# Prologue rework in the attention and MoE kernel: earlier load and statistics of the second batch, and more TensorE filler matmuls in the opening turns

A Trainium2 kernel in raw Bass, reviewed for correctness before it was run.

## The reference

~~~python
import numpy as np
import jax
import jax.numpy as jnp
def _softmax(x, axis=-1):
    return jax.nn.softmax(x, axis=axis)
def _gelu(x):
    return jax.nn.gelu(x, approximate=True)
def _silu(x):
    return jax.nn.silu(x)
def _sigmoid(x):
    return jax.nn.sigmoid(x)
def _layernorm(x, axis=-1, eps=1e-05):
    m = jnp.mean(x, axis=axis, keepdims=True)
    v = jnp.var(x, axis=axis, keepdims=True)
    return (x - m) / jnp.sqrt(v + eps)
def _scatter_add(tgt, idx, src, axis=0):
    return tgt.at[idx].add(src)
def _segment_sum(src, seg, n):
    return jax.ops.segment_sum(src, seg, n)
kernel_name = 'mk_xattn_ffn_d1_seqx_r8_9993b8'
def setup_inputs(seed: int=0):
    np.random.seed(seed)
    _w = jnp.asarray
    def _rec_inputs():
        import jax
        import jax.numpy as jnp
        _rk = jax.random.key(seed)
        x = -0.0002928 + 1 * jax.random.normal(jax.random.fold_in(_rk, 1), (8, 256, 128), jnp.float32)
        _lenS = 256 - jax.random.randint(jax.random.fold_in(_rk, 7), (8,), 0, max(1, 256 // 4) + 1, jnp.int32)
        _lenS2 = 256 - jax.random.randint(jax.random.fold_in(_rk, 8), (8,), 0, max(1, 256 // 4) + 1, jnp.int32)
        _ctx_512P = jax.random.normal(jax.random.fold_in(_rk, 11), (8, 16, 64), jnp.float32)
        _ctx_512c = jax.random.dirichlet(jax.random.fold_in(_rk, 511), 0.3 * jnp.ones((16,), jnp.float32), (8, 256))
        _ctx_512t = jnp.einsum('bsk,bkd->bsd', _ctx_512c, _ctx_512P)
        _ctx_512t = _ctx_512t * jax.lax.rsqrt(jnp.mean(jnp.square(_ctx_512t)) + 1e-12) * 0.953939
        ctx_512 = 0.00222621 + 0.99962 * (_ctx_512t + 0.3 * jax.random.normal(jax.random.fold_in(_rk, 611), (8, 256, 64), jnp.float32))
        return (x, ctx_512)
    x, ctx_512 = _rec_inputs()
    def _L0_xattn_setup():
        import jax, jax.numpy as jnp
        import numpy as np
        B, T, TC, C, CC, H = (2, 256, 64, 128, 64, 16)
        D = C // H
        def _heads(t):
            b, l, _ = t.shape
            return t.reshape(b, l, H, D).transpose(0, 2, 1, 3)
        key = jax.random.key(seed)
        ks = jax.random.split(key, 18)
        w = lambda k, i, o: jax.random.normal(k, (i, o), jnp.float32) / np.sqrt(i).astype(np.float32)
        return {'x': jax.random.normal(ks[0], (B, T, C), jnp.float32), 'cross_input': jax.random.normal(ks[1], (B, TC, CC), jnp.float32), 'Wk': w(ks[2], C, C), 'bk': jnp.zeros((C,), jnp.float32), 'Wq': w(ks[3], C, C), 'bq': jnp.zeros((C,), jnp.float32), 'Wv': w(ks[4], C, C), 'bv': jnp.zeros((C,), jnp.float32), 'Wck': w(ks[5], CC, C), 'bck': jnp.zeros((C,), jnp.float32), 'Wcq': w(ks[6], C, C), 'bcq': jnp.zeros((C,), jnp.float32), 'Wcv': w(ks[7], CC, C), 'bcv': jnp.zeros((C,), jnp.float32), 'Wp': w(ks[8], C, C), 'bp': jnp.zeros((C,), jnp.float32)}
    _L0_xattn_all = _L0_xattn_setup()
    _L0_xattn_in = {k: v for k, v in _L0_xattn_all.items() if k in ('Wk', 'bk', 'Wq', 'bq', 'Wv', 'bv', 'Wck', 'bck', 'Wcq', 'bcq', 'Wcv', 'bcv', 'Wp', 'bp')}
    del _L0_xattn_all
    def _L0_ffn_setup():
        import jax, jax.numpy as jnp
        import numpy as np
        N_EXPERTS = 8
        TOP_K = 2
        D_MODEL = 128
        HIDDEN = 512
        ROUTED_H = 128
        BATCH, SEQ = (2, 512)
        key = jax.random.key(seed)
        ks = jax.random.split(key, 8)
        std = 0.02
        return {'x': jax.random.normal(ks[0], (BATCH, SEQ, D_MODEL), dtype=jnp.float32), 'w12': std * jax.random.normal(ks[1], (N_EXPERTS, 2 * ROUTED_H, D_MODEL), dtype=jnp.float32), 'w3': std * jax.random.normal(ks[2], (N_EXPERTS, D_MODEL, ROUTED_H), dtype=jnp.float32), 'shared_w1': std * jax.random.normal(ks[3], (HIDDEN, D_MODEL), dtype=jnp.float32), 'shared_w2': std * jax.random.normal(ks[4], (HIDDEN, D_MODEL), dtype=jnp.float32), 'shared_w3': std * jax.random.normal(ks[5], (D_MODEL, HIDDEN), dtype=jnp.float32), 'router_w': std * jax.random.normal(ks[6], (N_EXPERTS, D_MODEL), dtype=jnp.float32), 'expert_bias': jnp.zeros((N_EXPERTS,), dtype=jnp.float32)}
    _L0_ffn_all = _L0_ffn_setup()
    _L0_ffn_in = {k: v for k, v in _L0_ffn_all.items() if k in ('w12', 'w3', 'shared_w1', 'shared_w2', 'shared_w3', 'router_w', 'expert_bias')}
    del _L0_ffn_all
    return {'x': x, 'ctx_512': ctx_512, 'L0_xattn_Wk': _L0_xattn_in['Wk'], 'L0_xattn_bk': _L0_xattn_in['bk'], 'L0_xattn_Wq': _L0_xattn_in['Wq'], 'L0_xattn_bq': _L0_xattn_in['bq'], 'L0_xattn_Wv': _L0_xattn_in['Wv'], 'L0_xattn_bv': _L0_xattn_in['bv'], 'L0_xattn_Wck': _L0_xattn_in['Wck'], 'L0_xattn_bck': _L0_xattn_in['bck'], 'L0_xattn_Wcq': _L0_xattn_in['Wcq'], 'L0_xattn_bcq': _L0_xattn_in['bcq'], 'L0_xattn_Wcv': _L0_xattn_in['Wcv'], 'L0_xattn_bcv': _L0_xattn_in['bcv'], 'L0_xattn_Wp': _L0_xattn_in['Wp'], 'L0_xattn_bp': _L0_xattn_in['bp'], 'L0_ffn_w12': _L0_ffn_in['w12'], 'L0_ffn_w3': _L0_ffn_in['w3'], 'L0_ffn_shared_w1': _L0_ffn_in['shared_w1'], 'L0_ffn_shared_w2': _L0_ffn_in['shared_w2'], 'L0_ffn_shared_w3': _L0_ffn_in['shared_w3'], 'L0_ffn_router_w': _L0_ffn_in['router_w'], 'L0_ffn_expert_bias': _L0_ffn_in['expert_bias']}
def reference(x, ctx_512, L0_xattn_Wk, L0_xattn_bk, L0_xattn_Wq, L0_xattn_bq, L0_xattn_Wv, L0_xattn_bv, L0_xattn_Wck, L0_xattn_bck, L0_xattn_Wcq, L0_xattn_bcq, L0_xattn_Wcv, L0_xattn_bcv, L0_xattn_Wp, L0_xattn_bp, L0_ffn_w12, L0_ffn_w3, L0_ffn_shared_w1, L0_ffn_shared_w2, L0_ffn_shared_w3, L0_ffn_router_w, L0_ffn_expert_bias):
    import jax
    import jax.numpy as jnp
    def _L0_xattn_ref(x, cross_input, Wk, bk, Wq, bq, Wv, bv, Wck, bck, Wcq, bcq, Wcv, bcv, Wp, bp):
        import jax, jax.numpy as jnp
        import numpy as np
        B, T, TC, C, CC, H = (2, 256, 64, 128, 64, 16)
        D = C // H
        def _heads(t):
            b, l, _ = t.shape
            return t.reshape(b, l, H, D).transpose(0, 2, 1, 3)
        scale = np.float32(1.0 / np.sqrt(D))
        q = _heads(x @ Wq + bq)
        k = _heads(x @ Wk + bk)
        v = _heads(x @ Wv + bv)
        att = jnp.einsum('bhqd,bhkd->bhqk', q, k) * scale
        causal = jnp.tril(jnp.ones((T, T), bool))
        att = jnp.where(causal[None, None], att, -jnp.inf)
        y = jnp.einsum('bhqk,bhkd->bhqd', jax.nn.softmax(att, axis=-1), v)
        qc = _heads(x @ Wcq + bcq)
        kc = _heads(cross_input @ Wck + bck)
        vc = _heads(cross_input @ Wcv + bcv)
        attc = jnp.einsum('bhqd,bhkd->bhqk', qc, kc) * scale
        y = y + jnp.einsum('bhqk,bhkd->bhqd', jax.nn.softmax(attc, axis=-1), vc)
        y = y.transpose(0, 2, 1, 3).reshape(x.shape[0], T, C)
        return y @ Wp + bp
    def _L0_ffn_ref(x, w12, w3, shared_w1, shared_w2, shared_w3, router_w, expert_bias):
        import jax, jax.numpy as jnp
        import numpy as np
        N_EXPERTS = 8
        TOP_K = 2
        D_MODEL = 128
        HIDDEN = 512
        ROUTED_H = 128
        BATCH, SEQ = (2, 512)
        b, s, d = x.shape
        xf = x.reshape(-1, d)
        shared = jax.nn.silu(xf @ shared_w1.T) * (xf @ shared_w2.T) @ shared_w3.T
        scores = jax.nn.sigmoid(xf @ router_w.T)
        _, top_idx = jax.lax.top_k(scores + expert_bias, TOP_K)
        mask = jax.nn.one_hot(top_idx, N_EXPERTS, dtype=xf.dtype).sum(axis=-2)
        gates = scores * mask
        h12 = jnp.einsum('td,ehd->teh', xf, w12)
        h1, h2 = jnp.split(h12, 2, axis=-1)
        h = jax.nn.silu(h1) * h2 * gates[:, :, None]
        routed = jnp.einsum('teh,edh->td', h, w3)
        return (shared + routed).reshape(b, s, d)
    x = x + _L0_xattn_ref(_layernorm(x, axis=-1), ctx_512, L0_xattn_Wk, L0_xattn_bk, L0_xattn_Wq, L0_xattn_bq, L0_xattn_Wv, L0_xattn_bv, L0_xattn_Wck, L0_xattn_bck, L0_xattn_Wcq, L0_xattn_bcq, L0_xattn_Wcv, L0_xattn_bcv, L0_xattn_Wp, L0_xattn_bp)
    x = x + _L0_ffn_ref(_layernorm(x, axis=-1), L0_ffn_w12, L0_ffn_w3, L0_ffn_shared_w1, L0_ffn_shared_w2, L0_ffn_shared_w3, L0_ffn_router_w, L0_ffn_expert_bias)
    return x
_drawn_inputs = setup_inputs
def setup_inputs(seed=0):
    import zlib
    import numpy as np
    out = dict(_drawn_inputs(seed))
    spreads = {'L0_xattn_bk': (0.0, 0.8),
     'L0_xattn_bq': (0.0, 0.454),
     'L0_xattn_bv': (0.0, 0.1),
     'L0_xattn_bck': (0.0, 0.8),
     'L0_xattn_bcq': (0.0, 0.39),
     'L0_xattn_bcv': (0.0, 0.1),
     'L0_xattn_bp': (0.0, 0.1),
     'L0_ffn_expert_bias': (0.0, 0.8)}
    factors = {'L0_ffn_w12': 8.0,
     'L0_ffn_w3': 8.0,
     'L0_ffn_shared_w1': 5.61,
     'L0_ffn_shared_w2': 5.551,
     'L0_ffn_shared_w3': 5.577,
     'L0_ffn_router_w': 8.0}
    for name, (base, spread) in spreads.items():
        noise = np.random.default_rng([zlib.crc32(name.encode()), seed]).standard_normal(out[name].shape)
        drawn = base * np.exp(spread * noise) if base else spread * noise
        out[name] = jnp.asarray(drawn.astype(out[name].dtype))
    for name, factor in factors.items():
        out[name] = (out[name] * factor).astype(out[name].dtype)
    return out
~~~

## The kernel before

This version passed the check below.

Parts that the change does not touch are left out, as marked.

~~~python
from contextlib import ExitStack
import concourse.bass as bass
from concourse import mybir
ALU = mybir.AluOpType
ACT = mybir.ActivationFunctionType
AX_X = mybir.AxisListType.X
F32 = mybir.dt.float32
F32R = mybir.dt.float32r
BF16 = mybir.dt.bfloat16
P = 128
B, T, C = 8, 256, 128
CC = 64
H, D = 16, 8
NT = T // P
GH = 4
NG = H // GH
UNITS = 2 * NG
QUAD = P // GH
EXPERTS, HID, SHARED = 8, 128, 512
CHUNKS = SHARED // HID + EXPERTS
PAIRS = CHUNKS // 2
SHARED_PAIRS = SHARED // HID // 2
SCALE = float(D) ** -0.5
EPS = 1e-5
MASKED = -1e30
COPIES = 3
ONE = COPIES
SLOTS = UNITS
# ... lines 29 to 38 left out
EARLY = [("xT", 1), ("tokens3", -1), ("yT", -1), ("vc", 0), None, ("v", 1), ("qkc", 1), ("tokens0", 0)]
LATE = [("tokens2", -1), ("qk", 1), ("out", -1), ("x2T", -1), ("cT", 1), ("route", -1), None, ("tokens1", 0)]
C_USES = [use for s in range(SLOTS)
          for use in (EARLY[s], LATE[s]) if use]
FIRST_USES = [name for name, off in C_USES if off == 1]
Y_USES = [use for s in range(SLOTS)
          for use in ((f"shift{shift_of(s)[0]}", shift_of(s)[1]), (f"value{values_of(s)[0]}", values_of(s)[1]))]
LAST_PAIRS = ([(p, -2) for p in sorted(pair_of(s)[0] for s in range(SLOTS) if pair_of(s) and pair_of(s)[1] == -2)]
              + [(p, -1) for p in range(PAIRS)])
DRAIN = ([("values", 0), ("act", 0), ("h2", 0), ("mul", 0), ("bank_c", "tokens2"), ("h1", 1), ("bank_c", "tokens3"),
# ... lines 49 to 55 left out
SETS = 3
WARM_EXP, WARM_MAX, FIRST_WARM = {3: 1, 4: 2}, {}, 1
class Turn:
    def __init__(self, eng, t, loop):
        self.eng, self.t, self.loop, self.known = eng, t, loop, {}
    def has(self, off):
        return self.loop or 0 <= self.t + off < B
    def at(self, t):
        return not self.loop and self.t == t
    def n(self, off, part=1, of=1):
        if not self.loop:
            return of * (self.t + off) + part
        key = (of, of * off + part)
        if key not in self.known:
            self.known[key] = self.eng.snap(self.t * of + (of * off + part))
        return self.known[key]
    def users_before(self, uses, name):
        at = [u[0] for u in uses].index(name)
        found, wrapped = [], False
        for back in range(1, 2 * len(uses)):
            turns, i = divmod(at - back, len(uses))
            off = uses[i][1] + turns
            if self.has(off) and not self.at(-1) or self.at(-1) and turns == 0 and uses[i][1] == 1:
                wrapped = wrapped or (not found and turns < 0)
                found.append((uses[i][0], off))
        return found, wrapped
def wait(eng, sem, n):
    if not isinstance(n, int) or n > 0:
        eng.wait_ge(sem, n)
def wait_apart(eng, sem, n, passed):
    wait(eng, sem, n)
    eng.sem_inc(passed, 1)
def turns(eng, one_turn, drain=None, first=None):
# ... lines 89 to 94 left out
    with eng.Fori(2, B - 2) as t:
        one_turn(Turn(eng, t, True))
    for t in (B - 2, B - 1):
        one_turn(Turn(eng, t, False))
# ... lines 99 to 103 left out
def attention_moe_program(nc, x, ctx_in, Wk, bk, Wq, bq, Wv, bv, Wck, bck, Wcq, bcq, Wcv, bcv, Wp, bp,
                          w12, w3, shared_w1, shared_w2, shared_w3, router_w, expert_bias, out):
    with ExitStack() as stack:
        def sb(name, shape, dt=F32):
            return stack.enter_context(nc.sbuf_tensor(name, shape, dt))
        def sem(name):
            return stack.enter_context(nc.semaphore(name))
# ... lines 111 to 138 left out
        w3T = sb("w3T", [P, CHUNKS, C])
        xin = sb("xin", [P, NT, C])
        stats1 = sb("stats1", [P, NT, 6])
        mv1 = sb("mv1", [P, NT, 2])
        var1 = sb("var1", [P, NT])
        rstd1 = sb("rstd1", [P, NT])
        xn = sb("xn", [P, NT, C])
        xT = sb("xT", [P, 2, T], F32R)
        cin = sb("cin", [P, NT, C])
# ... lines 148 to 179 left out
        S = stack.enter_context(nc.psum_tensor("S", [P, GH, 512], F32))
        A = stack.enter_context(nc.psum_tensor("A", [P, 512], F32))
        Bk = stack.enter_context(nc.psum_tensor("Bk", [P, 512], F32))
        Cb = stack.enter_context(nc.psum_tensor("Cb", [P, 512], F32))
        Y = stack.enter_context(nc.psum_tensor("Y", [P, T], F32))
        pair_banks = [(A[:, :], Bk[:, :])] + [(S[:, 2 * k, :], S[:, 2 * k + 1, :]) for k in range(SETS - 1)]
        w_qk_in = sem("w_qk_in")
        w_attn_in = sem("w_attn_in")
        bias_nat_in = sem("bias_nat_in")
        w_bias_in = sem("w_bias_in")
        w_ffn_in = sem("w_ffn_in")
        consts = sem("consts")
        w_split = sem("w_split")
        consts_dve = sem("consts_dve")
        perm_ready = sem("perm_ready")
        bias_ps = sem("bias_ps")
# ... lines 196 to 201 left out
        pool_passed = sem("pool_passed")
        x_in = sem("x_in")
        c_in = sem("c_in")
        xres_in = sem("xres_in")
# ... lines 206 to 219 left out
        SUM_STEPS = [1] * SHARED_PAIRS + [2 * NT] * (PAIRS - SHARED_PAIRS)
        masked = [sem(f"masked{u}") for u in range(NG)]
        ln1 = sem("ln1")
        rstd1_ready = sem("rstd1_ready")
        xT_ps, xT_hi, xT_lo = sem("xT_ps"), sem("xT_hi"), sem("xT_lo")
        cT_ps, cT_hi, cT_lo = sem("cT_ps"), sem("cT_hi"), sem("cT_lo")
# ... lines 226 to 249 left out
        def wait_bank(eng, turn, uses, free, name):
            found, wrapped = turn.users_before(uses, name)
            if uses is C_USES and turn.at(-1):
                found = found[1:2]
            elif uses is C_USES and turn.at(0) and wrapped:
                found = found[0:2]
            else:
                found = found[0:1]
            for before, off in found:
                s, part, of = free[before]
                wait(eng, s, turn.n(off, part, of))
        def bank_of(turn, name):
            return A if turn.at(-1) and FIRST_USES.index(name) % 2 else Cb
        def kept(u):
            return 3 * P if u < NG else 4 * P
        RAW_BANKS = PAIRS + CHUNKS // 4
        N_CONSTS = 7
        def raw_banks(turn, s):
            if turn.at(0):
                return [s] if s < SLOTS - 1 else []
            return [SLOTS - 1 + s] if turn.at(1) and SLOTS - 1 + s < RAW_BANKS else []
        block = stack.enter_context(nc.Block())
        @block.sync
        def _(sp):
            def load_x(b):
                sp.dma_start(xin[:, :, :], x[b].rearrange("(t p) c -> p t c", p=P)).then_inc(x_in, 16)
            def load_c(b):
                sp.dma_start(cin[:, :, 0:CC], ctx_in[b].rearrange("(t p) c -> p t c", p=P)).then_inc(c_in, 16)
            load_x(0)
            for i, w in enumerate((Wq, Wk)):
                sp.dma_start(wx[:, i, :], w).then_inc(w_qk_in, 16)
            load_c(0)
            for i, w in enumerate((Wcq, Wv)):
                sp.dma_start(wx[:, 2 + i, :], w).then_inc(w_attn_in, 16)
            for i, w in enumerate((Wck, Wcv)):
                sp.dma_start(wc[:, i, :], w).then_inc(w_attn_in, 16)
            sp.dma_start(wp[:, :], Wp).then_inc(w_ffn_in, 16)
            sp.dma_start(router_raw[:, :], router_w).then_inc(w_ffn_in, 16)
            for j, w in enumerate((shared_w1, shared_w2)):
                for c in range(2):
                    sp.dma_start(w12_raw[:, 0:SHARED_PAIRS, j, c],
                                 w.rearrange("(a c p) i -> c p a i", p=P, c=2)[c]).then_inc(w_ffn_in, 16)
            for j in range(2):
                for c in range(2):
                    sp.dma_start(w12_raw[:, SHARED_PAIRS:PAIRS, j, c],
                                 w12.rearrange("(a c) (j p) i -> j c p a i", p=P, c=2)[j, c]).then_inc(w_ffn_in, 16)
            sp.dma_start(w3_raw[:, 0:SHARED // HID, :],
                         shared_w3.rearrange("d (c h) -> d c h", h=HID)).then_inc(w_ffn_in, 16)
            sp.dma_start(w3_raw[:, SHARED // HID:CHUNKS, :], w3.rearrange("e d h -> d e h")).then_inc(w_ffn_in, 16)
            def place(turn, u):
                if not turn.has(1):
                    return
                kind, g = divmod(u, NG)
                if turn.at(-1) and u == 0:
                    sp.wait_ge(qk_filled, 2)
                if g == 0:
                    wait(sp, proj_hi[kind], turn.n(1, 2, 2))
                    wait(sp, proj_lo[kind], turn.n(1, 2, 2))
                if turn.has(0):
                    wait(sp, scores[u], turn.n(0, 4, 4))
                for c, (q_part, k_part) in enumerate(((0, 2), (0, 3), (1, 2))):
                    sp.dma_start(qk[c::GH, u, :, :].bitcast(F32),
                                 nat[g::GH, kind, q_part:k_part + 1:k_part - q_part, :].bitcast(F32)).then_inc(placed[u], 16)
            def one_turn(turn):
                t = turn.t
                if turn.loop or 0 <= t + 2 < B:
                    wait(sp, ln1, turn.n(1, 6, 6))
                    load_x(t + 2)
                for u in (0, 1, 2):
                    place(turn, u)
                if turn.has(-2):
                    wait(sp, summed[PAIRS - 1], turn.n(-2, SUM_STEPS[-1], SUM_STEPS[-1]))
                    sp.dma_start(out[t - 2].rearrange("(t p) c -> p t c", p=P), acc[:, :, :]).then_inc(out_sent, 16)
                place(turn, 3)
                if turn.loop or 0 <= t + 2 < B:
                    wait(sp, cT_ps, turn.n(1))
                    load_c(t + 2)
                if turn.has(0):
                    wait(sp, xresb_ready, turn.n(-1))
                    sp.dma_start(xres[:, :, :], x[t].rearrange("(t p) c -> p t c", p=P)).then_inc(xres_in, 16)
                for u in range(NG, UNITS):
                    place(turn, u)
            turns(sp, one_turn)
            sp.wait_ge(out_sent, 16 * B)
        @block.tensor
        def _(pe):
            def parts(dst, pairs_):
                for i, (a, m) in enumerate(pairs_):
                    mm = nc.tensor.matmul(dst, a, m, start=(i == 0), stop=(i == len(pairs_) - 1))
                return mm
            def three(w_hi, w_lo, m_hi, m_lo):
                return [(w_hi, m_hi), (w_hi, m_lo), (w_lo, m_hi)]
            def raw_bank(i):
                if i == 0:
                    pe.wait_ge(v_ready[0], 1)
                    pe.wait_ge(w_ffn_in, 16 * 12)
                    nc.tensor.transpose(Bk[:, 0:EXPERTS], router_raw[:, :], ident[0:EXPERTS, 0:EXPERTS])
                wait(pe, raw_hi, i)
                wait(pe, raw_lo, min(i, PAIRS))
                for k in range(4):
                    block_ = (w12_raw[:, i, k // 2, k % 2, :] if i < PAIRS else w3_raw[:, 4 * (i - PAIRS) + k, :])
                    mm = nc.tensor.transpose(A[:, k * P:(k + 1) * P], block_, ident[:, :])
                mm.then_inc(raw_T, 1)
            def exp_scores(u, half):
                for j in (2 * half, 2 * half + 1):
                    r = slice(QUAD * j, QUAD * (j + 1))
                    nc.tensor.matmul(S[:, j, 0:T], qk[r, u, 1, 0:P], qs[r, u % 2, :], start=True, stop=True)
                    q0 = P if u < NG else 0
                    mm = nc.tensor.matmul(S[:, j, T:2 * T - q0], qk[r, u, 1, P:T], qs[r, u % 2, q0:T],
                                          start=False, stop=True, skip_group_check=True)
                return mm
            def max_scores(u, half):
                js = (2 * half, 2 * half + 1)
                for j in js:
                    r = slice(QUAD * j, QUAD * (j + 1))
                    if u < NG:
                        nc.tensor.matmul(S[:, j, T:T + P], qk[r, u, 0, 0:P], qk[r, u, 1, 0:P], start=True, stop=True)
                        mm = nc.tensor.matmul(S[:, j, 0:T], qk[r, u, 0, P:T], qk[r, u, 1, :],
                                              start=False, stop=True, skip_group_check=True)
                    else:
                        for q in range(NT):
                            mm = nc.tensor.matmul(S[:, j, q * T:(q + 1) * T], qk[r, u, 0, q * P:(q + 1) * P],
                                                  qk[r, u, 1, :], start=(q == 0), stop=True,
                                                  skip_group_check=(q > 0))
                return mm
            pe.wait_ge(consts, 1)
            def fill(bank, n):
                for _ in range(n):
                    nc.tensor.matmul(bank[:, 0:T], ident_bf[:, :], causal[:, :].unsqueeze(1).broadcast_to([P, 2, P]),
                                     start=True, stop=True)
            def keep_warm(turn, s, counts):
                if turn.at(0) and s >= 2 or turn.at(1) and s <= 4:
                    bank, n = Bk, FIRST_WARM
                elif turn.loop or turn.t >= 2 or turn.at(1) and s > 5:
                    bank, n = A, counts.get(s, 0)
                else:
                    return
                fill(bank, n)
            def exp_pass(turn, s):
                if turn.has(0):
                    for half in range(2):
                        if half == 0:
                            wait(pe, shifted[s], turn.n(0))
                        keep_warm(turn, s, WARM_EXP)
                        un, on = shift_of(s)
                        if turn.has(on):
                            wait(pe, reduced[un], turn.n(on, half + 1, 2))
                        else:
                            wait(pe, exped[s - 1], turn.n(0, half + 1, 2))
                        exp_scores(s, half).then_inc(scores[s], 1)
            def hidden(turn, pair, w, i=0):
                p, o = pair
                if w == 0 and p == 0:
                    wait(pe, x2T_hi, turn.n(o))
                    wait(pe, x2T_lo, turn.n(o))
                if w == 0 and p == 0 and turn.at(1):
                    pe.wait_ge(raw_hi, RAW_BANKS)
                    pe.wait_ge(raw_lo, PAIRS)
                if w == 1 and i == 0:
                    if p > 0:
                        wait(pe, summed[p - 1], turn.n(o, SUM_STEPS[p - 1], SUM_STEPS[p - 1]))
                    elif turn.loop or turn.t + o > 0:
                        wait(pe, summed[PAIRS - 1], turn.n(o - 1, SUM_STEPS[-1], SUM_STEPS[-1]))
                bank = pair_banks[i % SETS][w]
                for c in range(2):
                    mm = parts(bank[:, c * T:(c + 1) * T],
                               three(w12_hi[:, p, w, c, :], w12_lo[:, p, w, c, :], x2T[:, 0, :], x2T[:, 1, :]))
                mm.then_inc(ffn[p], 1)
            def shift_rows(turn, s):
# ... lines 419 to 425 left out
            def maxima(turn, s, half):
                u, o = max_pass(s)
                if turn.has(o):
                    if half == 0:
                        wait(pe, placed[u], turn.n(o, 16 * COPIES, 16 * COPIES))
                        if turn.at(-1) and u == 0:
                            pe.wait_ge(consts_dve, 2)
                    keep_warm(turn, s, WARM_MAX)
                    if turn.has(0):
# ... lines 435 to 470 left out
            def bank_c(turn, use):
                if use is None or not turn.has(use[1]):
                    return
                name, o = use
                bank = bank_of(turn, name)
                if name == "xT":
                    wait(pe, ln1, turn.n(o, 6, 6))
                    wait_bank(pe, turn, C_USES, c_free, name)
                    for tt in range(NT):
                        mm = nc.tensor.transpose(bank[:, tt * P:(tt + 1) * P], xn[:, tt, :], ident[:, :])
                    mm.then_inc(xT_ps, 1)
                elif name == "cT":
                    wait(pe, c_in, turn.n(o, 1, 1) * 16 if not turn.loop else turn.n(o, 16, 16))
                    wait_bank(pe, turn, C_USES, c_free, name)
                    for tt in range(NT):
# ... lines 486 to 516 left out
                elif name in ("v", "vc"):
                    kind = 0 if name == "v" else 1
                    if turn.at(-1):
                        pe.wait_ge(w_split, 10)
                    wait_bank(pe, turn, C_USES, c_free, name)
                    src, wh, wl = ((xT, wx_hi[:, 3, :], wx_lo[:, 3, :]) if kind == 0 else
                                   (cT, wc_hi[:, 1, :], wc_lo[:, 1, :]))
                    for kt in range(NT):
                        hi, lo = (src[:, i, kt * P:(kt + 1) * P] for i in range(2))
                        mm = parts(bank[:, kt * P:(kt + 1) * P], [(hi, wh), (lo, wh), (hi, wl)])
                    mm.then_inc(v_ps[kind], 1)
                elif name.startswith("tokens"):
                    kind, tt = divmod(int(name[-1]), NT)
                    wait(pe, yT_ready[NG * kind + NG - 1], turn.n(o))
                    wait_bank(pe, turn, C_USES, c_free, name)
                    for g in range(NG):
                        mm = nc.tensor.transpose(bank[:, g * P:(g + 1) * P],
                                                 yT[:, NG * kind + g, tt * P:(tt + 1) * P], ident[:, :])
                    mm.then_inc(tokens, 1)
                elif name == "out":
                    wait(pe, yT_sb, turn.n(o))
                    wait_bank(pe, turn, C_USES, c_free, name)
                    for tt in range(NT):
                        mm = parts(bank[:, tt * P:(tt + 1) * P], [(y_sumT[:, tt * P:(tt + 1) * P], wp[:, :])])
                    mm.then_inc(out_ps, 1)
                elif name == "route":
                    wait(pe, x2T_hi, turn.n(o))
                    wait(pe, x2T_lo, turn.n(o))
                    wait_bank(pe, turn, C_USES, c_free, name)
                    for tt in range(NT):
                        hi, lo = (x2T[:, i, tt * P:(tt + 1) * P] for i in range(2))
                        mm = parts(bank[:, tt * EXPERTS:(tt + 1) * EXPERTS],
                                   [(hi, router_hi[:, :]), (lo, router_hi[:, :]), (hi, router_lo[:, :])])
                    mm.then_inc(route_ps, 1)
            def first(turn):
                bank_c(turn, ("xT", 1))
                pe.wait_ge(bias_nat_in, 16 * 4)
                pe.wait_ge(perm_ready, 1)
                nc.tensor.matmul(Y[:, 0:4], perm[:, :], bias_nat[:, :],
                                 start=True, stop=True).then_inc(bias_ps, 1)
                bank_c(turn, ("qk", 1))
                bank_c(turn, ("cT", 1))
                for half in range(2):
                    maxima(turn, 6, half)
                bank_c(turn, ("v", 1))
                bank_c(turn, ("qkc", 1))
                shift_rows(turn, 7)
                for half in range(2):
                    maxima(turn, 7, half)
            def one_turn(turn):
                for s in range(SLOTS):
                    exp_pass(turn, s)
                    if pair_of(s):
                        if h1_of(s) and turn.has(h1_of(s)[1]):
                            hidden(turn, h1_of(s), 0)
                        if turn.at(1) and s == 2:
                            fill(Bk, 3)
                        bank_c(turn, EARLY[s])
                        if turn.has(pair_of(s)[1]):
                            hidden(turn, pair_of(s), 1)
                        shift_rows(turn, s)
                        for half in range(2):
                            maxima(turn, s, half)
                        values(turn, s)
                        if turn.has(pair_of(s)[1]):
                            w3_product(turn, pair_of(s))
                    else:
                        shift_rows(turn, s)
                        maxima(turn, s, 0)
                        if turn.has(h1_of(s)[1]):
                            hidden(turn, h1_of(s), 0)
                        bank_c(turn, EARLY[s])
                        maxima(turn, s, 1)
                        values(turn, s)
                    for i in raw_banks(turn, s):
                        raw_bank(i)
                    bank_c(turn, LATE[s])
            def drain(turn):
                for step, i in DRAIN:
                    if step == "h1":
                        if i < SETS:
                            wait(pe, exped[UNITS - 1], turn.n(-1, i, 2))
                        else:
                            p, o = LAST_PAIRS[i - SETS]
# ... lines 601 to 608 left out
                    elif step == "warm":
                        fill(Y, i)
                    elif step == "bank_c":
                        bank_c(turn, (i, -1))
            turns(pe, one_turn, drain, first)
        @block.scalar
        def _(act):
# ... lines 616 to 619 left out
            act.dma_start(ebias[:, :], expert_bias.rearrange("(a c) -> a c", a=1).broadcast_to([P, EXPERTS])).then_inc(w_bias_in, 16)
            act.wait_ge(consts, 1)
            nc.scalar.copy(perm[:, :].rearrange("p (q g) -> p q g", g=NG),
                           ident[:, :].rearrange("p (g q) -> p q g", g=NG)).then_inc(perm_ready, 1)
            nothing = shifts[:, :, :].rearrange("p t q -> p (t q)").unsqueeze(1).broadcast_to([P, UNITS, T])
            def from_bank_c(turn, use):
                if use is None or not turn.has(use[1]):
                    return
                name, o = use
# ... lines 629 to 641 left out
                elif name in ("qk", "qkc"):
                    kind = 0 if name == "qk" else 1
                    if turn.at(-1):
                        act.wait_ge(consts_dve, 3)
                    wait(act, proj_ps[kind], turn.n(o))
                    for i in range(2):
# ... lines 648 to 662 left out
            def first(turn):
                act.wait_ge(consts_dve, 1)
                nc.scalar.activation(qk[:, :, 1, :], nothing, ACT.Identity, bias=one_row[:, 0:1]).then_inc(qk_filled, 1)
                from_bank_c(turn, ("xT", 1))
# ... lines 667 to 670 left out
            def one_turn(turn):
                for s in range(SLOTS):
# ... lines 673 to 685 left out
                    for i in raw_banks(turn, s):
                        act.wait_ge(raw_T, i + 1)
                        if i == 0:
                            nc.scalar.copy(router_hi[:, :], Bk[:, 0:EXPERTS]).then_inc(router_ready, 1)
                        if i < PAIRS:
                            nc.scalar.copy(w12_hi[:, i].rearrange("p a b i -> p (a b i)"), A[:, :]).then_inc(raw_hi, 1)
# ... lines 692 to 705 left out
        def _(dve):
            def low_part(dst, src, hi):
                return nc.vector.tensor_tensor(dst, src, hi.bitcast(F32), ALU.subtract)
            def normalise(turn, off, done, base, of, src, stats, mv, dst, rstd_ready, rstd, first):
                if first:
                    for tt in range(NT):
# ... lines 712 to 720 left out
            def from_bank_c(turn, use):
                if use is None or not turn.has(use[1]):
                    return
                name, o = use
# ... lines 725 to 742 left out
                elif name in ("v", "vc"):
                    kind = 0 if name == "v" else 1
                    wait(dve, v_ps[kind], turn.n(o))
                    if not turn.loop and turn.t + o == 0:
                        dve.wait_ge(consts, N_CONSTS)
                    for kt in range(NT):
                        r_ = nc.vector.tensor_tensor(
# ... lines 750 to 763 left out
                elif name == "out":
# ... lines 765 to 768 left out
                    wait(dve, ln2, turn.n(o, 1, 7))
                    normalise(turn, o, ln2, 1, 7, x1, stats2, mv2, x2n, rstd2_ready, rstd2, True)
            def compare(turn, o):
                wait(dve, routed, turn.n(o, 2, 8))
# ... lines 773 to 826 left out
            start = Turn(dve, 0, False)
            dve.wait_ge(x_in, 16)
            normalise(start, 0, ln1, 0, 6, xin, stats1, mv1, xn, rstd1_ready, rstd1, True)
            dve.wait_ge(consts, 4)
            nc.vector.reduce_sum(one_row[:, :], one_build[:, :], AX_X).then_inc(consts_dve, 1)
            nc.vector.tensor_copy(ident_bf[:, :], ident[:, :]).then_inc(consts_dve, 1)
            splits = [(by_place(wx_hi[:, 0:2, :]), by_place(wx_lo[:, 0:2, :]), by_unit(wx[:, 0:2, :])),
                      (by_place(wx_hi[:, 2:3, :]), by_place(wx_lo[:, 2:3, :]), by_unit(wx[:, 2:3, :])),
# ... lines 835 to 844 left out
            split(splits[0:1], 0)
            normalise(start, 0, ln1, 0, 6, xin, stats1, mv1, xn, rstd1_ready, rstd1, False)
            def shift_queries(turn, s):
                u, o = shift_of(s)
                if turn.has(o):
                    wait(dve, shift_T[u], turn.n(o))
                    nc.vector.tensor_tensor(qs[:, u % 2, :], qk[:, u, 0, :].bitcast(F32), Y[:, :],
                                            ALU.subtract).then_inc(shifted[u], 1)
            def reduce_half(turn, s, half):
                u, o = max_pass(s)
                hs = slice(2 * half, 2 * half + 2)
                if u < NG:
                    wait_apart(dve, scores[u], turn.n(o, half + 1, 4), dve_passed)
                else:
                    wait(dve, scores[u], turn.n(o, half + 1, 4))
                if turn.at(-1) and u == 0 and half == 0:
                    dve.wait_ge(consts, 5)
                dst = shifts[:, :, :].rearrange("p q (j r) -> p q j r", r=QUAD)[:, :, hs, ONE]
                if u < NG:
                    for k in range(2):
                        for q in (1, 0):
                            keys = T if q else P
                            j = 2 * half + k
                            r_ = nc.vector.tensor_tensor_reduce(
                                out=masked_s[:, j, T - q * T:T - q * T + keys], in0=S[:, j, T - q * T:T - q * T + keys],
                                in1=later_keys[:, T - keys:T], scale=1.0, scalar=MASKED,
                                op0=ALU.add, op1=ALU.max, accum_out=dst[:, q, k:k + 1])
                    r_.then_inc(reduced[u], 1)
                else:
                    nc.vector.tensor_reduce(dst.rearrange("p q j -> p j q"),
                                            S[:, hs, :].rearrange("p j (q k) -> p j q k", q=NT),
                                            AX_X, ALU.max).then_inc(reduced[u], 1)
            def first(turn):
                from_bank_c(turn, ("xT", 1))
                dve.wait_ge(bias_ps, 1)
                nc.vector.tensor_copy(bias_col[:, :], Y[:, 0:4]).then_inc(consts_dve, 1)
                dve.wait_ge(consts_dve, 3)
                from_bank_c(turn, ("qk", 1))
                dve.wait_ge(w_attn_in, 16 * 4)
                split(splits[1:], 2)
                from_bank_c(turn, ("cT", 1))
                for half in range(2):
                    reduce_half(turn, 6, half)
                dve.wait_ge(w_bias_in, 16 * 4)
                from_bank_c(turn, ("v", 1))
                shift_queries(turn, 7)
                for half in range(2):
                    reduce_half(turn, 7, half)
                from_bank_c(turn, ("qkc", 1))
                dve.wait_ge(x_in, 16 * 2)
                normalise(turn, 2, ln1, 0, 6, xin, stats1, mv1, xn, rstd1_ready, rstd1, True)
                normalise(turn, 2, ln1, 0, 6, xin, stats1, mv1, xn, rstd1_ready, rstd1, False)
            def one_turn(turn):
                for s in range(SLOTS):
                    late = EARLY[s] and EARLY[s][0] in ("xT", "qkc", "tokens0")
                    if not late:
                        from_bank_c(turn, EARLY[s])
                    pr = pair_of(s)
                    if s == 6 and turn.has(2):
                        wait(dve, x_in, turn.n(2, 16, 16))
                        normalise(turn, 2, ln1, 0, 6, xin, stats1, mv1, xn, rstd1_ready, rstd1, True)
                    if s == 6 and turn.has(-1):
                        compare(turn, -1)
                    if pr and turn.has(pr[1]):
                        activate(turn, pr)
                    shift_queries(turn, s)
                    if pr and turn.has(pr[1]):
                        times_h2(turn, pr)
                    if late and s not in (6, 7):
                        from_bank_c(turn, EARLY[s])
                    if s == 3 and turn.has(-1):
                        normalise(turn, -1, ln2, 1, 7, x1, stats2, mv2, x2n, rstd2_ready, rstd2, False)
                    if turn.has(max_pass(s)[1]):
                        for half in range(2):
                            if s == 7 and half == 1:
                                from_bank_c(turn, EARLY[s])
                            reduce_half(turn, s, half)
                    elif s == 7:
                        from_bank_c(turn, EARLY[s])
                    if s == 6:
                        from_bank_c(turn, EARLY[s])
                    if s == 3:
                        from_bank_c(turn, LATE[s])
                    if pr and turn.has(pr[1]):
                        add_up(turn, pr)
                    if turn.at(0):
                        for i in [i for i in raw_banks(turn, s) if i < PAIRS]:
                            dve.wait_ge(raw_hi, i + 1)
                            if i == 0:
                                low_part(router_lo[:, :], Bk[:, 0:EXPERTS], router_hi[:, :])
                            low_part(w12_lo[:, i].rearrange("p a b i -> p (a b i)"), A[:, :],
                                     w12_hi[:, i].rearrange("p a b i -> p (a b i)")).then_inc(raw_lo, 1)
                    if s == 7 and turn.has(2):
                        wait(dve, xT_ps, turn.n(1))
                        normalise(turn, 2, ln1, 0, 6, xin, stats1, mv1, xn, rstd1_ready, rstd1, False)
                    if s != 3:
                        from_bank_c(turn, LATE[s])
                    if s == 7 and turn.has(-1):
                        choose(turn, -1)
            def drain(turn):
                for step, i in DRAIN:
# ... lines 946 to 951 left out
                    elif step == "x2n":
                        normalise(turn, -1, ln2, 1, 7, x1, stats2, mv2, x2n, rstd2_ready, rstd2, False)
                    elif step == "bank_c":
                        from_bank_c(turn, (i, -1))
# ... lines 956 to 961 left out
        def _(pool):
            def select(dst, compare, fill, base, pattern, step):
                return nc.gpsimd.affine_select(out=dst, in_=dst, compare_op=compare, fill=fill, base=base,
                                               pattern=pattern, channel_multiplier=step)
            def rstd(turn, off, stats_done, part, of, mv, var, dst, ready):
# ... lines 967 to 994 left out
            pool.wait_ge(built, 1)
            select(ident[:, :], ALU.not_equal, 1.0, 0, [[-1, P]], 1).then_inc(consts, 1)
            pool.wait_ge(built, 6)
            select(one_build[:, :], ALU.not_equal, 1.0, -ONE, [[-QUAD, GH]], 1).then_inc(consts, 1)
            select(causal[:, :], ALU.is_ge, MASKED, 0, [[-1, P]], 1).then_inc(consts, 1)
            nc.gpsimd.memset(half_power[:, :], -0.5).then_inc(consts, 1)
            pool.wait_ge(consts, 4)
            rstd(Turn(pool, 0, False), 0, ln1, 4, 6, mv1, var1, rstd1, rstd1_ready)
            select(later_keys[:, P:T], ALU.is_ge, MASKED, 0, [[-1, P]], 1).then_inc(consts, 1)
            pool.wait_ge(ln1, 6)
            nc.gpsimd.memset(vs[:, :, :, :, :], 0.0).then_inc(built, 1)
            nc.gpsimd.memset(earlier[:, :, :], 1.0).then_inc(built, 1)
            pool.wait_ge(built, 8)
            nc.gpsimd.memset(vs[:, :, :, :, D:D + 1], 1.0).then_inc(consts, 1)
            select(earlier[:, :, :], ALU.is_gt, 0.0, 0, [[1, EXPERTS], [-1, EXPERTS]], 0).then_inc(consts, 1)
            pool.wait_ge(w_bias_in, 16 * 4)
            def one_turn(turn):
                for s in range(SLOTS):
# ... lines 1013 to 1018 left out
                    if s == 1 and turn.has(-1):
                        if turn.at(B):
                            for tt in range(NT):
                                wait(pool, normed, turn.n(-1, 3 + tt, 4))
# ... lines 1023 to 1031 left out
                    if s == 6:
                        if turn.has(-1):
                            route(turn, -1, 0)
                        if turn.has(2):
                            rstd(turn, 2, ln1, 4, 6, mv1, var1, rstd1, rstd1_ready)
                        if turn.has(-1):
                            route(turn, -1, 1)
            turns(pool, one_turn)
_INS = ['x', 'ctx_512', 'L0_xattn_Wk', 'L0_xattn_bk', 'L0_xattn_Wq', 'L0_xattn_bq', 'L0_xattn_Wv', 'L0_xattn_bv',
# ... lines 1041 to 1043 left out
_OUT = (B, T, C)
def kernel(**inputs):
# ... lines 1046 to 1051 left out
    for name in _INS:
        a = _np.ascontiguousarray(inputs[name])
        arrays[f"in_{name}_dram"] = a
        args.append(nc.dram_tensor(f"in_{name}_dram", a.shape, _mybir.dt.from_np(a.dtype), kind="ExternalInput").ap())
    args.append(nc.dram_tensor("out_0_dram", _OUT, _mybir.dt.float32, kind="ExternalOutput").ap())
# ... lines 1057 to 1060 left out
~~~

## The change

The change shortens the start of the pipeline. The load of batch 1's `x` moves ahead of the large FFN weight loads, and DVE takes that batch's layer-norm statistics before the first score maxima, so GpSimd can compute `rstd1` sooner. TensorE also gets filler matmuls into the idle bank `Bk` during the first turn and through all of turn 0, so that its clock is already raised when the real work arrives.

~~~diff
--- before.py
+++ after.py
@@ -284,8 +284,10 @@
             for i, w in enumerate((Wck, Wcv)):
                 sp.dma_start(wc[:, i, :], w).then_inc(w_attn_in, 16)
             sp.dma_start(wp[:, :], Wp).then_inc(w_ffn_in, 16)
             sp.dma_start(router_raw[:, :], router_w).then_inc(w_ffn_in, 16)
+            sp.wait_ge(ln1, 6)
+            load_x(1)
             for j, w in enumerate((shared_w1, shared_w2)):
                 for c in range(2):
                     sp.dma_start(w12_raw[:, 0:SHARED_PAIRS, j, c],
                                  w.rearrange("(a c p) i -> c p a i", p=P, c=2)[c]).then_inc(w_ffn_in, 16)
@@ -311,9 +313,9 @@
                     sp.dma_start(qk[c::GH, u, :, :].bitcast(F32),
                                  nat[g::GH, kind, q_part:k_part + 1:k_part - q_part, :].bitcast(F32)).then_inc(placed[u], 16)
             def one_turn(turn):
                 t = turn.t
-                if turn.loop or 0 <= t + 2 < B:
+                if turn.loop or 0 < t + 2 < B and not turn.at(-1):
                     wait(sp, ln1, turn.n(1, 6, 6))
                     load_x(t + 2)
                 for u in (0, 1, 2):
                     place(turn, u)
@@ -377,9 +379,9 @@
                 for _ in range(n):
                     nc.tensor.matmul(bank[:, 0:T], ident_bf[:, :], causal[:, :].unsqueeze(1).broadcast_to([P, 2, P]),
                                      start=True, stop=True)
             def keep_warm(turn, s, counts):
-                if turn.at(0) and s >= 2 or turn.at(1) and s <= 4:
+                if turn.at(0) or turn.at(1) and s <= 4:
                     bank, n = Bk, FIRST_WARM
                 elif turn.loop or turn.t >= 2 or turn.at(1) and s > 5:
                     bank, n = A, counts.get(s, 0)
                 else:
@@ -555,12 +557,16 @@
                 nc.tensor.matmul(Y[:, 0:4], perm[:, :], bias_nat[:, :],
                                  start=True, stop=True).then_inc(bias_ps, 1)
                 bank_c(turn, ("qk", 1))
                 bank_c(turn, ("cT", 1))
+                pe.wait_ge(consts_dve, 2)
+                pe.wait_ge(consts, 3)
+                fill(Bk, 10)
                 for half in range(2):
                     maxima(turn, 6, half)
                 bank_c(turn, ("v", 1))
                 bank_c(turn, ("qkc", 1))
+                fill(Bk, 2)
                 shift_rows(turn, 7)
                 for half in range(2):
                     maxima(turn, 7, half)
             def one_turn(turn):
@@ -882,18 +888,18 @@
                 from_bank_c(turn, ("qk", 1))
                 dve.wait_ge(w_attn_in, 16 * 4)
                 split(splits[1:], 2)
                 from_bank_c(turn, ("cT", 1))
+                dve.wait_ge(x_in, 16 * 2)
+                normalise(turn, 2, ln1, 0, 6, xin, stats1, mv1, xn, rstd1_ready, rstd1, True)
                 for half in range(2):
                     reduce_half(turn, 6, half)
                 dve.wait_ge(w_bias_in, 16 * 4)
                 from_bank_c(turn, ("v", 1))
                 shift_queries(turn, 7)
                 for half in range(2):
                     reduce_half(turn, 7, half)
                 from_bank_c(turn, ("qkc", 1))
-                dve.wait_ge(x_in, 16 * 2)
-                normalise(turn, 2, ln1, 0, 6, xin, stats1, mv1, xn, rstd1_ready, rstd1, True)
                 normalise(turn, 2, ln1, 0, 6, xin, stats1, mv1, xn, rstd1_ready, rstd1, False)
             def one_turn(turn):
                 for s in range(SLOTS):
                     late = EARLY[s] and EARLY[s][0] in ("xT", "qkc", "tokens0")
~~~

## The check

The check is the build for the chip, then a run in the instruction-level simulator with its race detector on. The run must end, and the outputs must be finite and agree with the reference within bounds. The ways it can end:

A. it passes
B. a data race: two accesses to the same memory (SBUF, PSUM or DRAM) that nothing orders, a PSUM bank conflict among them
C. a semaphore race: a wait that different increments can meet, or an increment or clear that is not ordered with a wait and can change what the wait sees
D. deadlock or hang: instructions wait on each other for ever, whether the build finds the cycle, the simulator stops, or the run times out
E. NaN or inf turns up in an output or on the way
F. wrong values: finite, but they differ from the reference by more than the check allows
G. a read of memory that was never written or still holds another tile's data, or an access out of bounds
H. the build refuses the kernel: no space, an operand or instruction that the hardware rules do not allow, or a check of the builder such as low-precision accumulation
I. the chip stops the program with an error

## The review, before the run

**Early `load_x(1)` on SP.** The wait `sp.wait_ge(ln1, 6)` comes after the loads that DVE needs to reach 6: `x[0]` and `w_qk_in`. Nothing on that path waits for the FFN loads queued behind it, so there is no cycle. All twelve `w_ffn_in` loads are still issued, which matches `16 * 12`. `xin` is overwritten only after batch 0's normalise has finished, as before.

**Trip count of `load_x`.** Turn -1 is now skipped, and turn 0 loads batch 2 after `ln1` reaches 12. Each batch is loaded once. `x_in` reaches 32 only after its first 16 were consumed.

**Statistics moved on DVE.** `dve.wait_ge(x_in, 16 * 2)` depends only on SP's early load. `ln1` then counts 7 to 10. The shown lower waits (PE's and GpSimd's 6) are thresholds already passed. The `False` half, which rewrites `xn`, stays at the end of `first`. `mv1` and `stats1` are free at `ln1` 6. Safe.

**Fills in `first`.** `consts_dve` 2 covers `ident_bf` and `consts` 3 covers `causal`; each semaphore's increments come from one engine in order. At turn -1 `bank_of` hands out only `A` and `Cb`, so nobody reads `Bk`. Safe.

**`keep_warm` at turn 0.** This place deserves the least trust. The old test was `turn.at(0) and s >= 2`; the new one is plain `turn.at(0)`, which adds `fill(Bk, 1)` at s = 0 and s = 1.

- At s = 0 the fills come before any reader of `Bk`. Safe.
- `raw_banks` gives `[0]` at turn 0, s = 0. PE therefore ends that slot with `raw_bank(0)`, which transposes the router into `Bk[:, 0:EXPERTS]`. Four transposes into `A` follow, the last raising `raw_T`.
- ACT waits for `raw_T` 1 and reads `nc.scalar.copy(router_hi[:, :], Bk[:, 0:EXPERTS])`.
- DVE waits for `raw_hi` 1 and reads the same columns in `low_part(router_lo[:, :], Bk[:, 0:EXPERTS], router_hi[:, :])`. Only after that does it raise `raw_lo`.
- PE's next step is `bank_c(turn, LATE[0])`. That is `tokens2` with offset -1, so it returns at turn 0.
- PE then enters `exp_pass(turn, 1)`: it waits for `shifted[1]` and fills `Bk[:, 0:256]`.

`shifted[1]` comes from DVE's `shift_queries` in slot 0, well before DVE's raw section, so it says nothing about the router reads. The wait on `reduced` follows the fill, and slot 0's reductions also precede the raw section. ACT's read is not behind any semaphore PE waits on here either.

The first PE wait in the printed code that covers both reads is in `raw_bank(1)`: `wait(pe, raw_hi, i)` and `wait(pe, raw_lo, min(i, PAIRS))` with i = 1. It stands at the end of s = 1, after the new fills. That is why the `s >= 2` guard was sound.

The overlap is also real in time. `shifted[1]` was met long before, because slot 0's maxima ran in between. PE goes from the `raw_T` transpose almost straight into the fill while ACT begins its read. The fill also covers the same bank and quadrants, which the Trainium skill's PSUM page describes as a collision between TensorE writes and ScalarE or VectorE reads.

If the race were not reported, `router_hi` or `router_lo` could hold values of `causal` (0 or -1e30) and routing would be wrong. An unordered PE write against ACT and DVE reads should be reported first.

**Other `Bk` users.** `hidden` starts using the bank at turn 1, and the turn-1 fill condition is unchanged. Shapes and dtypes of the fills are those already used.

Chances: A 4%, B 88%, C 1%, D 2%, E 1%, F 3%, G 0.4%, H 0.4%, I 0.2%.

Forecast: B

## The result

The version failed with a data race.

~~~text
PsumBankConflict: PSUM bank conflict (core 0): Activation READ(Bk) and the earlier PE WRITE(Bk) both use PSUM bank 5, partitions 0-31, and nothing orders them: the earlier instruction is PE instruction #88 and engine Activation is only synchronized with PE instructions through #82. Two engines may not access one 2048-byte PSUM bank within the same 32-partition quadrant at the same time, reads included and whether or not their bytes overlap (here partitions 0-127 on PE and 0-127 on Activation): the bank is one single-ported RAM per partition and the hardware does not arbitrate. On trn2 the NEFF runs to completion and NRT reports TRAINIUM_NC_ERROR_TYPE_PSUM_COLLISION (NRT_EXEC_COMPLETED_WITH_ERR, code 1004), a colliding read can return corrupted data and a colliding Activation or DVE write is mostly dropped; measured for every pairing of a PE write, an Activation read or write and a DVE read or write in one block, clean across quadrants and across banks. Order the two with a semaphore wait, or put them on different banks. (neuron-cc's scheduler fences such pairs, in a pass concourse does not run; Tile serializes the accesses to each PSUM bank.)
Prior Instruction I-449 :  PE Matmult out=[dt.float32@Bk_set:[[512, 128], [1, 256]]] in=[dt.bfloat16@causal_set:[[128, 128], [0, 2], [1, 128]], dt.bfloat16@ident_bf_set:[[128, 128], [1, 128]]] start_tensor_calc=True stop_tensor_calc=True tile_size=(128, 128) tile_position=(0, 0) 
Current Instruction I-3011 : ACT TensorCopy wait:S[raw_T]>=1 out=[dt.float32r@router_hi_set:[[8, 128], [1, 8]]] in=[dt.float32@Bk_set:[[512, 128], [1, 8]]]  update:S[router_ready]++1
~~~

## The repair

A later version passed the same check. Against the failing version:

~~~diff
--- before.py
+++ after.py
@@ -374,19 +374,19 @@
                                                   qk[r, u, 1, :], start=(q == 0), stop=True,
                                                   skip_group_check=(q > 0))
                 return mm
             pe.wait_ge(consts, 1)
             def fill(bank, n):
                 for _ in range(n):
                     nc.tensor.matmul(bank[:, 0:T], ident_bf[:, :], causal[:, :].unsqueeze(1).broadcast_to([P, 2, P]),
                                      start=True, stop=True)
             def keep_warm(turn, s, counts):
-                if turn.at(0) or turn.at(1) and s <= 4:
+                if turn.at(0) and s >= 2 or turn.at(1) and s <= 4:
                     bank, n = Bk, FIRST_WARM
                 elif turn.loop or turn.t >= 2 or turn.at(1) and s > 5:
                     bank, n = A, counts.get(s, 0)
                 else:
                     return
                 fill(bank, n)
             def exp_pass(turn, s):
                 if turn.has(0):
                     for half in range(2):
~~~

## Why

The fault is one condition in `keep_warm`. The old test was `if turn.at(0) and s >= 2 or turn.at(1) and s <= 4:`. The failing version has `if turn.at(0) or turn.at(1) and s <= 4:`, so PE also issues filler matmuls into `Bk[:, 0:256]` in slots 0 and 1 of turn 0.

`Bk` is not idle there. At turn 0 `raw_banks` gives `[0]` for s = 0. PE ends that slot with `raw_bank(0)`, which transposes the router weights into `Bk[:, 0:EXPERTS]`. Four transposes into `A` follow, and the last one carries `mm.then_inc(raw_T, 1)`.

Two engines then read the router columns:
- ACT runs `nc.scalar.copy(router_hi[:, :], Bk[:, 0:EXPERTS])` after `act.wait_ge(raw_T, i + 1)`.
- DVE runs `low_part(router_lo[:, :], Bk[:, 0:EXPERTS], router_hi[:, :])` after `raw_hi` reaches 1.

PE does not wait for either before its next fill. `bank_c(turn, LATE[0])` is `tokens2` with offset -1 and returns at turn 0. `exp_pass(turn, 1)` comes next, and the loop over `half` calls `keep_warm(turn, s, WARM_EXP)` each time.

The tool's numbers fit this. ACT is synchronized with PE through #82. If #82 is the last transpose of `raw_bank(0)` and only matmuls and transposes are counted, the sequence is:
- #83: the fill of half 0;
- #84 to #87: the four score matmuls of `exp_scores(1, 0)`;
- #88: the fill of half 1, the instruction named as the earlier write.

The printed operands, `causal` and `ident_bf` into 256 columns of `Bk`, are those of `fill`. The reader waits on `raw_T` and writes `router_hi`.

The first PE wait in the printed code that covers both reads is in `raw_bank(1)`: `raw_hi` at 1 and `raw_lo` at 1. It stands at the end of slot 1, after that slot's fills.

This is more than sharing a bank. The fill uses `start=True` and covers columns 0 to 7, so it overwrites the router transpose itself. The tool places that write before ACT's read.

The repair restores `turn.at(0) and s >= 2`, its only changed line. The first turn-0 fill then comes in slot 2, after `raw_bank(1)` has waited for ACT and DVE. Later raw banks transpose only into `A`, so the remaining fills meet no reader of the router columns. This cures the fault, because the write that raced is gone or ordered by existing semaphores.

The earlier `load_x(1)`, the changed `load_x` condition, the moved statistics on DVE and the fills in `first` all remain in the version that passed. They are not part of the fault.

The repair also drops the slot 0 fills, which by the code precede the router transpose and any reader of it. Suppressing only the slot 1 fills should also suffice (not run). The evidence does not show whether DVE's read would have been reported too. The absolute PE numbers cannot be counted from the start of the program, because lines are left out.

## On a chip

Yes, it would probably do harm: the Trainium skill's PSUM page says that a TensorE write and a ScalarE read on one bank and quadrant at once raise a collision error and mostly give the reader wrong data. By the code, a fill that lands before the read also replaces the router columns with values of `causal`, even with no simultaneous access. How the accesses would fall in time on a chip was not run.

## The review in hindsight

The review was right. The deciding step was following PE from the transpose that raises `raw_T` to its next instructions, and asking for the first PE wait that proves ACT and DVE have read `Bk`. In the printed code it found that wait in `raw_bank(1)`, behind the new fills.

One detail was too small. The review says the change "adds `fill(Bk, 1)` at s = 0 and s = 1", as if there were one fill per slot. `keep_warm` is called in each half of `exp_pass`, and again in each half of `maxima`, where `FIRST_WARM` applies even though `WARM_MAX` is empty. In each half the wait on `reduced` does follow that half's `exp_pass` fill, but the fill of half 1 also stands behind half 0's wait. The tool's number fits the fill of half 1. The conclusion is unaffected.

## What to carry to other kernels

When a change widens the range of slots in which filler work writes a PSUM bank, list every other user of that bank in the new slots, including one-time setup work. For each reader, find the wait on the writing engine that proves the read is over, and check that it stands before the new write in that engine's program order. A guard such as `s >= 2` may be what provides that ordering. PSUM must be guarded by bank and quadrant, so a scratch write needs the same ordering as a real one.
